# A change to a kernel

A Trainium2 kernel in raw Bass. Each change is traced through the code before it is run; then its result is given, and at the end why.

## The inputs

From the reference program:

~~~python
kernel_name = 'mk_lm_tower_d1_tok_ids512_r4_1aec15'
~~~

The reference program's inputs, by name, type and shape:

~~~text
x: int32 [8, 256]
fside_BSS_pre_trace: float32 [8, 256, 256]
fside_BSS_post_trace: float32 [8, 256, 256]
fside_BSS_attention: float32 [8, 256, 256]
L0_tok_latent_pre_weight: float32 [1, 256, 256]
L0_tok_latent_post_weight: float32 [1, 256, 256]
L0_tok_latent_pre_tau_s: float32 [1, 256, 256]
L0_tok_latent_post_tau_s: float32 [1, 256, 256]
L0_tok_v_w: float32 [128, 256]
L0_tok_v_b: float32 [128]
L0_attn_W_qkvb: float32 [1544, 128]
L0_attn_W_o: float32 [128, 512]
L0_attn_ln_g: float32 [128]
L0_attn_ln_b: float32 [128]
L0_ffn_and_w1: float32 [160, 160]
L0_ffn_and_b1: float32 [160]
L0_ffn_and_w2: float32 [160, 160]
L0_ffn_and_b2: float32 [160]
L0_ffn_or_w1: float32 [160, 160]
L0_ffn_or_b1: float32 [160]
L0_ffn_or_w2: float32 [160, 160]
L0_ffn_or_b2: float32 [160]
L0_ffn_xor_w1: float32 [160, 160]
L0_ffn_xor_b1: float32 [160]
L0_ffn_xor_w2: float32 [160, 160]
L0_ffn_xor_b2: float32 [160]
~~~

## The kernel

This version passes the check below. Parts that the changes do not touch are left out, as marked.

~~~python
from contextlib import ExitStack
import numpy as np
import concourse.bass as bass
from concourse import mybir
F32 = mybir.dt.float32
I32 = mybir.dt.int32
ALU = mybir.AluOpType
ACT = mybir.ActivationFunctionType
AX_X = mybir.AxisListType.X
P = 128
STEPS = 8
NEUR = 256
E = 128
HEADS, DH = 8, 64
NT = STEPS * NEUR // P
NPT = P // STEPS
HALVES = NEUR // P
SB = 2
CH = STEPS // SB
FEAT = 2 * 2 * DH
XW = 2 * DH + 2
QW = 4
NQ = P // 32
COMP = 2 * HEADS * STEPS + 3 * HEADS
OFF_SUM, OFF_BETA = 2 * HEADS * STEPS, 2 * HEADS * STEPS + 2 * HEADS
GE = 160
HID = 3 * GE
GIN = 8
DT = 0.001
EPS = 1e-5
ROUND = 12582912.0
C_ID, C_M16, C_M4, C_CAUS, C_RAMP, C_IOTA = 0, 128, 144, 148, 212, 276
C_ALL = 292
SOLVE_LINKS, BACK_LINKS = 41, 24
def av(t, off, *dims, parts=P, p0=0):
    a = t[:]
    step = a.ap[0][0]
    return bass.AP(a.tensor, a.offset + p0 * step + off, [[step, parts]] + [list(d) for d in dims])
def build(nc, spk_rows, spk_cols, pre, post, att, wpre, wpost, tpre, tpost, vwT, vb, wqkvT, woT, lng, lnb,
          w1, w2, b2, consts, out):
    ctx = ExitStack()
    with ctx:
        def sb(name, shape, dt=F32):
            return ctx.enter_context(nc.sbuf_tensor(name, shape, dt))
        def sem(name):
            return ctx.enter_context(nc.semaphore(name))
        cst = sb("cst", [P, C_ALL])
        X = sb("X", [P, 2, 2 * HEADS * XW])
        spk_i = X[:, 0, 0:STEPS * NEUR].bitcast(I32)
        vst = sb("vst", [P, NT * HEADS * DH])
# ... lines 51 to 57 left out
        F = sb("F", [P, 2, 2 * HEADS * FEAT])
# ... lines 59 to 65 left out
        wo = sb("wo", [P, 4, E])
        gam = sb("gam", [P, E])
# ... lines 68 to 71 left out
        hb_tok = sb("hb_tok", [P, NT * E])
        x_tok = sb("x_tok", [P, NT * E])
        xT = sb("xT", [P, NT * E])
        stat = sb("stat", [P, 4, 6])
        mv = sb("mv", [P, 2, 4, 2])
        veps = sb("veps", [P, 2, 4])
        rstd = sb("rstd", [P, 2, 4])
        mhalf = sb("mhalf", [P, 4])
        xs = sb("xs", [P, 2, P])
        FT = sb("FT", [P, HEADS, 2, 2, P])
# ... lines 82 to 91 left out
        nn = sb("nn", [P, STEPS * HEADS * STEPS])
        den = sb("den", [P, STEPS * HEADS])
        wc = sb("wc", [P, STEPS * HEADS * STEPS])
        wt = sb("wt", [P, 2, HEADS * STEPS])
        vs = sb("vs", [P, 2, HEADS * DH])
        wexp = sb("wexp", [P, 2, HEADS, P])
        oT = sb("oT", [P, 2, 4, P])
        xa = sb("xa", [P, 2 * E])
        xn = sb("xn", [P, 2 * E])
        h2 = sb("h2", [P, 2 * E])
        z = sb("z", [P, 2 * E])
        fin = sb("fin", [P, 2 * E])
        bits = sb("bits", [P, 2 * 64])
        top = sb("top", [P, 8])
        rem = sb("rem", [P, 8])
        U = sb("U", [P, 2, GIN])
        UT = sb("UT", [GIN, 2, P])
        w1s = sb("w1s", [GIN, 2, HID])
        w2s = sb("w2s", [P, HID])
        b2s = sb("b2s", [P, 3])
        junk = sb("junk", [P, 6, GE])
        opm = sb("opm", [P, 2, 3])
        nop = sb("nop", [P, 2, 3])
        anyop = sb("anyop", [P, 2])
        act2 = sb("act2", [P, 2])
        y = sb("y", [P, 12])
        res = sb("res", [P, 4])
        hot = sb("hot", [P, 64])
        comp_d = nc.dram_tensor("comp_scratch", (NT * P, COMP), F32, kind="Internal").ap()
        w_d = nc.dram_tensor("w_scratch", (NT * P, HEADS * STEPS), F32, kind="Internal").ap()
        pqk = ctx.enter_context(nc.psum_tensor("pqk", [P, 1024], F32))
        pv = ctx.enter_context(nc.psum_tensor("pv", [P, 512], F32))
        ptr = ctx.enter_context(nc.psum_tensor("ptr", [P, 2, 512], F32))
        pgr = ctx.enter_context(nc.psum_tensor("pgr", [P, 2, 512], F32))
        pms = ctx.enter_context(nc.psum_tensor("pms", [P, 512], F32))
        ident = cst[:, C_ID:C_ID + P]
        s_cst, s_tau, s_wgt, s_spk, s_w = (sem(n) for n in (
            "consts_in", "taus_in", "latent_weights_in", "spikes_in", "weights_in"))
        s_trace = [sem("trace_in0"), sem("trace_in1")]
        s_exp = sem("latent_exp_done")
# ... lines 132 to 140 left out
        s_f, s_ftr, s_fev = sem("features_ready"), sem("features_transposed"), sem("features_evacuated")
        s_gram, s_comp = sem("gram_ready"), sem("blocks_ready")
        s_cout = [sem("blocks_stored0"), sem("blocks_stored1")]
        s_cin, s_wc, s_wout = sem("blocks_loaded"), sem("mix_weights_solved"), sem("mix_weights_stored")
        s_bload, s_wexp = sem("back_tiles_loaded"), sem("mix_weights_expanded")
        s_oT, s_oTs, s_y, s_xa = sem("out_product"), sem("out_evacuated"), sem("wo_product"), sem("residual_added")
        s_bvar, s_brstd = sem("back_variance"), sem("back_rstd")
        s_u, s_ut, s_uts = sem("mlp_in_ready"), sem("mlp_in_transposed"), sem("mlp_in_evacuated")
        s_hid, s_mlp = sem("hidden_ready"), sem("hidden_used")
        s_res, s_out = sem("result_ready"), sem("result_stored")
        s_settled = sem("wait_carried")
        block = ctx.enter_context(nc.Block())
        def settled(eng):
            eng.sem_inc(s_settled, 1)
        @block.sync
        def _(sp):
            for credit_of, n in ((s_anew, 2), (s_atr, 2), (s_aev, 2), (s_hev, 2), (s_htr, 2), (s_htok, 2), (s_v, 2),
                                 (s_relu, 1), (s_vev, 1), (s_f, 32), (s_ftr, 16), (s_fev, 2), (s_comp, 2),
                                 (s_cout[0], 16), (s_cout[1], 16), (s_wc, 1), (s_wout, 16), (s_hb, 1), (s_xT, 1),
                                 (s_oT, 1), (s_y, 1), (s_oTs, 1), (s_wexp, 1), (s_xa, 1), (s_hid, 1), (s_ut, 1),
                                 (s_uts, 1), (s_mlp, 1), (s_out, 16)):
                sp.sem_inc(credit_of, n)
            sp.dma_start(lat[:, 2, :], tpre.rearrange("(f p) j -> p f j", p=P)).then_inc(s_tau, 16)
            sp.dma_start(lat[:, 3, :], tpost.rearrange("(f p) j -> p f j", p=P)).then_inc(s_tau, 16)
            sp.dma_start(lat[:, 0, :], wpre.rearrange("(f p) j -> p f j", p=P)).then_inc(s_wgt, 16)
            sp.dma_start(lat[:, 1, :], wpost.rearrange("(f p) j -> p f j", p=P)).then_inc(s_wgt, 16)
            with sp.Fori(0, HALVES) as hf:
                for k in range(CH):
                    sp.wait_ge(s_anew, hf * CH + k + 1)
                    settled(sp)
                    for n, src in enumerate((pre, post, att)):
                        sp.dma_start(trace[k % 2][n].rearrange("p (b j) -> p b j", b=SB),
                                     src[SB * k:SB * k + SB, bass.ds(hf * P, P), :].rearrange("b p j -> p b j")
                                     ).then_inc(s_trace[k % 2], 16)
            with sp.Fori(0, NT // 2) as m:
                t0 = m * 2
                for u in range(2):
                    sp.wait_ge(s_comp, t0 + (u + 1 + 2))
                    settled(sp)
                    sp.wait_ge(s_vev, t0 + (u + 1 + 1))
                    settled(sp)
                    sp.dma_start(comp_d[bass.ds((t0 + u) * P, P), :], comp[:, u, :]).then_inc(s_cout[u], 16)
            with sp.Fori(0, HALVES) as hf:
                for u in range(2):
                    sp.wait_ge(s_cout[u], hf * 64 + (64 + 16))
                    settled(sp)
                sp.wait_ge(s_wc, hf + 1)
                settled(sp)
                sp.dma_start(cc[:], comp_d[bass.ds(hf * (NT * P // 2), NT * P // 2), :].rearrange(
                    "(p s) c -> p (s c)", s=STEPS)).then_inc(s_cin, 16)
                sp.wait_ge(s_wc, hf + 2)
                settled(sp)
                sp.dma_start(w_d[bass.ds(hf * (NT * P // 2), NT * P // 2), :].rearrange(
                    "(p s) c -> p (s c)", s=STEPS), wc[:]).then_inc(s_wout, 16)
            sp.wait_ge(s_wout, 16 + 16 * HALVES)
            with sp.Fori(0, NT // 2) as pr:
                sp.wait_ge(s_wexp, pr * 2 + 1)
                settled(sp)
                sp.wait_ge(s_oT, pr * 2 + 1)
                settled(sp)
                for u in range(2):
                    sp.dma_start(wt[:, u, :], w_d[bass.ds((pr * 2 + u) * P, P), :]).then_inc(s_bload, 16)
                    sp.dma_start(vs[:, u, :], av(vst, (pr * 2 + u) * 512, [1, 512])).then_inc(s_bload, 16)
                sp.wait_ge(s_res, pr + 1)
                settled(sp)
                for u in range(2):
                    sp.dma_start(out[:, bass.ds((pr * 2 + u) * NPT, NPT), :].rearrange("t i e -> i t e"),
                                 fin[:, u * E:(u + 1) * E]).then_inc(s_out, 16)
            sp.wait_ge(s_out, 16 * NT + 16)
        @block.gpsimd
        def _(pool):
            pool.dma_start(spk_i, spk_rows.partition_broadcast(P)).then_inc(s_spk, 16)
            pool.dma_start(col_i[:], spk_cols.rearrange("(f p) b -> p f b", p=P)).then_inc(s_spk, 16)
            pool.dma_start(cst[:], consts).then_inc(s_cst, 16)
            pool.dma_start(vw[:], vwT.rearrange("(c p) e -> p c e", p=P)).then_inc(s_w, 16)
            pool.dma_start(vbias[:], vb).then_inc(s_w, 16)
            pool.dma_start(wqkv[:], wqkvT).then_inc(s_w, 16)
            pool.dma_start(wo[:], woT.rearrange("(c p) e -> p c e", p=P)).then_inc(s_w, 16)
            pool.dma_start(gam[:], lng.partition_broadcast(P)).then_inc(s_w, 16)
            pool.dma_start(bet[:], lnb.partition_broadcast(P)).then_inc(s_w, 16)
            pool.dma_start(w1s[:], w1.rearrange("r k n -> k r n")).then_inc(s_w, 16)
            pool.dma_start(w2s[:], w2.partition_broadcast(P)).then_inc(s_w, 16)
            pool.dma_start(b2s[:], b2.partition_broadcast(P)).then_inc(s_w, 16)
            pool.wait_ge(s_lat, 1)
            with pool.Fori(0, HALVES) as hf:
                for k in range(CH):
                    u = k % 2
                    c = hf * CH + k
                    pool.wait_ge(s_trace[u], hf * (48 * CH // 2) + 48 * (k // 2 + 1))
                    pool.wait_ge(s_anew, c + 1)
                    settled(pool)
                    nc.gpsimd.tensor_tensor(new_pre[u].rearrange("p (b j) -> p b j", b=SB),
                                            trace[u][0].rearrange("p (b j) -> p b j", b=SB),
                                            av(lat, hf * NEUR + 2 * 512, [0, SB], [1, NEUR]), ALU.mult)
                    nc.gpsimd.tensor_tensor(inc_pre[u].rearrange("p (b j) -> p b j", b=SB),
                                            av(spk_f, SB * k * NEUR, [NEUR, SB], [1, NEUR]),
                                            av(lat, hf * NEUR, [0, SB], [1, NEUR]), ALU.mult).then_inc(s_prod, 1)
                    pool.wait_ge(s_prod, c + 1)
                    nc.gpsimd.tensor_tensor(new_pre[u], new_pre[u], inc_pre[u], ALU.add)
                    nc.gpsimd.tensor_tensor(dec_post[u].rearrange("p (b j) -> p b j", b=SB),
                                            trace[u][1].rearrange("p (b j) -> p b j", b=SB),
                                            av(lat, hf * NEUR + 3 * 512, [0, SB], [1, NEUR]),
                                            ALU.mult).then_inc(s_pre, 1)
            pool.wait_ge(s_w, 16 * 9)
            with pool.Fori(0, 2) as m:
                g0 = m * 2
                for u in range(2):
                    pool.wait_ge(s_var, g0 + (u + 1))
                    nc.gpsimd.tensor_tensor(rstd[:, u, :], veps[:, u, :], mhalf[:], ALU.pow).then_inc(s_rstd, 1)
                    nc.gpsimd.tensor_tensor(av(hb_tok, (g0 + u) * 512, [E, 4], [1, E]),
                                            h_st[:, u, :].rearrange("p (t e) -> p t e", e=E),
                                            av(bet, 0, [0, 4], [1, E]), ALU.add).then_inc(s_hb, 1)
            with pool.Fori(0, NT // 2) as pr:
                pool.wait_ge(s_bload, pr * 64 + 64)
                for u in range(2):
                    pool.wait_ge(s_oT, pr * 2 + 1)
                    nc.gpsimd.tensor_tensor(wexp[:, u].rearrange("p h (i t) -> p h i t", t=STEPS),
                                            av(wt, u * 64, [STEPS, HEADS], [0, NPT], [1, STEPS]),
                                            av(cst, C_M16, [0, HEADS], [1, NPT], [0, STEPS]),
                                            ALU.mult).then_inc(s_wexp, 1)
                for n in range(2):
                    pool.wait_ge(s_bvar, pr * 2 + (n + 1))
                    nc.gpsimd.tensor_tensor(rstd[:, n, 0:2], veps[:, n, 0:2], mhalf[:, 0:2],
                                            ALU.pow).then_inc(s_brstd, 1)
        @block.scalar
        def _(act):
            act.wait_ge(s_tau, 32)
            nc.scalar.activation(lat[:, 2:4, :], lat[:, 2:4, :], ACT.Exp, scale=-1.0).then_inc(s_exp, 1)
            act.wait_ge(s_exp, 1)
            nc.scalar.activation(lat[:, 2:4, :], lat[:, 2:4, :], ACT.Exp, scale=-DT).then_inc(s_exp, 1)
            act.wait_ge(s_wgt, 32)
            nc.scalar.activation(lat[:, 0:2, :], lat[:, 0:2, :], ACT.Exp).then_inc(s_exp, 1)
            with act.Fori(0, HALVES) as hf:
                for k in range(CH):
                    act.wait_ge(s_atr, hf * CH + (k + 1 + 2))
                    for b in range(SB):
                        last = nc.scalar.activation(
# ... lines 278 to 293 left out
            def stage(t, u):
                act.wait_ge(s_v, t + 1)
                nc.scalar.activation(xs[:, u, :], av(xT, t * P, [1, P]), ACT.Copy).then_inc(s_xs, 1)
            def evacuate_qkv(t, u):
                act.wait_ge(s_qk, t + 1)
                act.wait_ge(s_f, t * 16 + 16)
                xv = X[:, u, :].rearrange("p (j w) -> p j w", w=XW)
                qk = pqk[:].rearrange("p (j d) -> p j d", d=DH)
                nc.scalar.activation(xv[:, :, 2:2 + DH], qk, ACT.Relu)
                nc.scalar.activation(xv[:, :, 2 + DH:XW], qk, ACT.Relu, scale=-1.0)
                nc.scalar.activation(xv[:, :, 0:2], qk[:, :, DH - 2:DH], ACT.Relu, scale=-1.0).then_inc(s_relu, 1)
                act.wait_ge(s_v, t + (1 + 2))
                nc.scalar.activation(av(vst, t * 512, [1, 512]), pv[:], ACT.Copy)
                act.wait_ge(s_cout[u], (t - u) * 8 + 16)
                nc.scalar.activation(comp[:, u, OFF_BETA:COMP], pms[:, 0:HEADS], ACT.Exp,
                                     scale=-1.0).then_inc(s_vev, 1)
            def evacuate_features(t):
                for h in range(HEADS):
                    act.wait_ge(s_ftr, t * 8 + (16 + h + 1))
                    nc.scalar.activation(FT[:, h].rearrange("p r q t -> p (r q t)"), ptr[:, h % 2, :],
                                         ACT.Copy).then_inc(s_fev, 1)
            act.wait_ge(s_xT, 4 + 1)
            stage(0, 0)
            stage(1, 1)
# ... lines 318 to 324 left out
            evacuate_qkv(NT - 1, 1)
            evacuate_features(NT - 2)
            evacuate_features(NT - 1)
            with act.Fori(0, NT // 2) as pr:
                for u in range(2):
                    act.wait_ge(s_oT, pr * 2 + (u + 2))
                    act.wait_ge(s_y, pr * 2 + 1)
                    nc.scalar.activation(oT[:, u].rearrange("p c t -> p (c t)"), ptr[:, u, :],
                                         ACT.Copy).then_inc(s_oTs, 1)
                act.wait_ge(s_ut, pr + 2)
                act.wait_ge(s_hid, pr * 2 + 1)
                nc.scalar.activation(UT[:].rearrange("k u t -> k (u t)"), pv[0:GIN, 0:2 * P],
                                     ACT.Copy).then_inc(s_uts, 1)
        @block.vector
        def _(dve):
            count = [0, 0]
            def link(ins):
                ins.then_inc(s_dve, 1)
                count[1] += 1
                dve.wait_ge(s_dve, count[0] + count[1])
            nc.vector.memset(mhalf[:], -0.5)
            nc.vector.memset(U[:], 1.0)
# ... lines 347 to 365 left out
                    def halves(out_, in0, col, in1, in0_fixed=None):
                        for b in range(SB):
                            js = slice(b * NEUR, (b + 1) * NEUR)
                            last = nc.vector.scalar_tensor_tensor(
                                out_[:, js], in0_fixed if in0_fixed is not None else in0[:, js],
                                av(col, hf * STEPS + SB * k + b, [1, 1]), in1[:, js], ALU.mult, ALU.add)
                        return last
# ... lines 373 to 469 left out
                def row(dst, coef, t, n, negate):
                    pr_ = av(prod, 0, [n * n, HEADS], [n, n], [1, n])
                    link(nc.vector.tensor_tensor(pr_, av(inv, 0, [8, HEADS], [1, n], [T3, n]),
                                                 av(coef, t * T3, [8, HEADS], [0, n], [1, n]), ALU.mult))
                    link(nc.vector.tensor_reduce(av(dst, t * T3, [8, HEADS], [1, n]), pr_, AX_X, ALU.add,
                                                 negate=negate))
# ... lines 476 to 487 left out
            assert count[1] - before == SOLVE_LINKS, count[1] - before
            count[:] = [0, before + SOLVE_LINKS * HALVES]
            def w2v(t):
                return t[:].rearrange("p (u e) -> p u e", u=2)
            before = count[1]
            with dve.Fori(0, NT // 2) as pr:
                count[0] = pr * BACK_LINKS
                def normalise(src, dst, n):
                    for u in range(2):
                        last = nc.vector.bn_stats(stat[:, u, :], src[:, u * E:(u + 1) * E])
                    link(last)
                    settled(dve)
                    for u in range(2):
                        last = nc.vector.bn_aggr(mv[:, 0, u, :], stat[:, u, :])
                    link(last)
                    nc.vector.tensor_scalar(veps[:, n, 0:2], mv[:, 0, 0:2, 1], EPS, None, ALU.add).then_inc(s_bvar, 1)
                    dve.wait_ge(s_brstd, pr * 2 + (n + 1))
                    for u in range(2):
                        last = nc.vector.tensor_scalar(dst[:, u * E:(u + 1) * E], src[:, u * E:(u + 1) * E],
                                                       mv[:, 0, u, 0:1], rstd[:, n, u:u + 1], ALU.subtract, ALU.mult)
                    link(last)
                dve.wait_ge(s_y, pr * 2 + 3)
                nc.vector.tensor_tensor(xa[:], av(x_tok, pr * 2 * E, [1, 2 * E]), pms[:, 0:2 * E],
                                        ALU.add).then_inc(s_xa, 1)
                dve.wait_ge(s_xa, pr + 2)
                normalise(xa, xn, 0)
                link(nc.vector.tensor_tensor(w2v(xn), w2v(xn), av(gam, 0, [0, 2], [1, E]), ALU.mult))
                link(nc.vector.tensor_tensor(h2[:], xn[:], av(hb_tok, pr * 2 * E, [1, 2 * E]), ALU.add))
                normalise(h2, z, 1)
                link(nc.vector.scalar_tensor_tensor(w2v(bits), av(z, 16, [E, 2], [1, 64]), 0.5,
                                                    av(cst, C_RAMP, [0, 2], [1, 64]), ALU.is_gt, ALU.mult))
                link(nc.vector.tensor_reduce(top[:], bits[:].rearrange("p (n b) -> p n b", b=16), AX_X, ALU.max))
                link(nc.vector.tensor_scalar(rem[:], top[:], -1.0, 16.0, ALU.mult, ALU.add))
                dve.wait_ge(s_ut, pr + 1)
                nc.vector.scalar_tensor_tensor(U[:, :, 0:4], top[:].rearrange("p (u n) -> p u n", u=2), 0.0,
                                               rem[:].rearrange("p (u n) -> p u n", u=2), ALU.is_gt, ALU.mult)
                nc.vector.tensor_copy(U[:, :, 4:7], av(z, 1, [E, 2], [1, 3])).then_inc(s_u, 1)
                link(nc.vector.tensor_scalar(opm[:], av(z, 1, [E, 2], [1, 3]), 0.5, None, ALU.is_gt))
                nc.vector.tensor_reduce(anyop[:], opm[:], AX_X, ALU.max)
                link(nc.vector.tensor_scalar(nop[:], opm[:], -1.0, 1.0, ALU.mult, ALU.add))
                nc.vector.tensor_tensor(opm[:, :, 1], opm[:, :, 1], nop[:, :, 0], ALU.mult)
                nc.vector.tensor_tensor(opm[:, :, 2], nop[:, :, 0], nop[:, :, 1], ALU.mult)
                link(nc.vector.tensor_scalar(act2[:], av(z, 0, [E, 2]), 0.5, 2.0, ALU.is_ge, ALU.mult))
                link(nc.vector.tensor_tensor(act2[:], act2[:], anyop[:], ALU.mult))
                for u in range(2):
                    dve.wait_ge(s_hid, pr * 2 + (u + 2))
                    for r in range(2):
                        for op in range(3):
                            last = nc.vector.scalar_tensor_tensor(
                                junk[:, r * 3 + op, :], pqk[:, r * 512 + op * GE:r * 512 + (op + 1) * GE], 0.0,
                                w2s[:, op * GE:(op + 1) * GE], ALU.max, ALU.mult,
                                accum_out=y[:, u * 6 + r * 3 + op:u * 6 + r * 3 + op + 1])
                    last.then_inc(s_mlp, 1)
                dve.wait_ge(s_mlp, pr * 2 + 3)
                link(nc.vector.tensor_tensor(y[:].rearrange("p (a o) -> p a o", o=3),
                                             y[:].rearrange("p (a o) -> p a o", o=3),
                                             av(b2s, 0, [0, 4], [1, 3]), ALU.add))
                link(nc.vector.tensor_tensor(y[:].rearrange("p (u r o) -> p u r o", r=2, o=3),
                                             y[:].rearrange("p (u r o) -> p u r o", r=2, o=3),
                                             av(opm, 0, [3, 2], [0, 2], [1, 3]), ALU.mult))
                link(nc.vector.tensor_reduce(res[:], y[:].rearrange("p (a o) -> p a o", o=3), AX_X, ALU.add))
                link(nc.vector.tensor_scalar(res[:], res[:], -1.0, 16.0, ALU.max, ALU.min))
                link(nc.vector.tensor_scalar(res[:], res[:], ROUND, ROUND, ALU.add, ALU.subtract))
                link(nc.vector.tensor_scalar(res[:], res[:], 0.0, 15.0, ALU.max, ALU.min))
                link(nc.vector.tensor_tensor(hot[:].rearrange("p (a k) -> p a k", k=16),
                                             av(cst, C_IOTA, [0, 4], [1, 16]), av(res, 0, [1, 4], [0, 16]),
                                             ALU.is_equal))
                link(nc.vector.tensor_tensor(w2v(hot), w2v(hot), av(act2, 0, [1, 2], [0, 32]), ALU.mult))
                link(nc.vector.tensor_tensor(av(z, 80, [E, 2], [1, 32]), av(z, 80, [E, 2], [1, 32]), w2v(hot), ALU.add))
                dve.wait_ge(s_out, pr * 32 + 16)
                nc.vector.tensor_tensor(fin[:], h2[:], z[:], ALU.add).then_inc(s_res, 1)
            assert count[1] - before == BACK_LINKS, count[1] - before
        @block.tensor
        def _(pe):
            mm, tr = nc.tensor.matmul, nc.tensor.transpose
            pe.wait_ge(s_cst, 16)
            with pe.Fori(0, HALVES) as hf:
                for k in range(CH):
                    c = hf * CH + k
                    pe.wait_ge(s_anew, c + (1 + 2))
                    pe.wait_ge(s_aev, c + 1)
                    for n in range(4):
                        last = tr(ptr[:, k % 2, n * P:(n + 1) * P], anew[k % 2][:, n * P:(n + 1) * P], ident)
                    last.then_inc(s_atr, 1)
            pe.wait_ge(s_aev, HALVES * CH + 2)
            pe.wait_ge(s_w, 16 * 9)
            with pe.Fori(0, 2) as m:
                g0 = m * 2
# ... lines 576 to 592 left out
            def project(t, u):
                pe.wait_ge(s_xs, t + 1)
                pe.wait_ge(s_relu, t + 1)
                for n in range(2):
                    last = mm(pqk[:, n * 512:(n + 1) * 512], xs[:, u, :], wqkv[:, n * 512:(n + 1) * 512],
                              start=True, stop=True)
                last.then_inc(s_qk, 1)
                pe.wait_ge(s_vev, t + 1)
                mm(pv[:], xs[:, u, :], wqkv[:, 1024:1536], start=True, stop=True)
                mm(pms[:, 0:HEADS], xs[:, u, :], wqkv[:, 1536:1544], start=True, stop=True).then_inc(s_v, 1)
# ... lines 603 to 612 left out
            def transpose_and_multiply(t, u):
                for h in range(HEADS):
                    pe.wait_ge(s_f, t * 16 + (32 + 2 * h + 2))
                    pe.wait_ge(s_fev, t * 8 + (h + 1))
                    for r in range(2):
                        for q in range(2):
                            src = (2 * h + q) * FEAT + r * 2 * DH
                            last = tr(ptr[:, h % 2, (2 * r + q) * P:(2 * r + q + 1) * P], F[:, u, src:src + P], ident)
                    last.then_inc(s_ftr, 1)
                    if h:
                        gram(t, u, h - 1)
                gram(t, u, HEADS - 1)
# ... lines 625 to 630 left out
            project(NT - 1, 1)
            transpose_and_multiply(NT - 2, 0)
            transpose_and_multiply(NT - 1, 1)
            with pe.Fori(0, NT // 2) as pr:
                for u in range(2):
                    pe.wait_ge(s_wexp, pr * 2 + (u + 2))
                    pe.wait_ge(s_oTs, pr * 2 + 1)
                    for h in range(HEADS):
                        p0 = DH * (h % 2)
                        last = mm(ptr[p0:p0 + DH, u, (h // 2) * P:(h // 2 + 1) * P], vs[:, u, h * DH:(h + 1) * DH],
                                  wexp[:, u, h, :], start=True, stop=True)
                    last.then_inc(s_oT, 1)
                pe.wait_ge(s_xa, pr + 1)
                for u in range(2):
                    pe.wait_ge(s_oTs, pr * 2 + (u + 2))
                    for c in range(4):
                        last = mm(pms[:, u * P:(u + 1) * P], oT[:, u, c, :], wo[:, c, :], start=(c == 0), stop=(c == 3))
                    last.then_inc(s_y, 1)
                pe.wait_ge(s_u, pr + 1)
                pe.wait_ge(s_uts, pr + 1)
                for u in range(2):
                    last = mm(pv[0:GIN, u * P:(u + 1) * P], U[:, u, :], ident, start=True, stop=True)
                last.then_inc(s_ut, 1)
                pe.wait_ge(s_uts, pr + 2)
                for u in range(2):
                    pe.wait_ge(s_mlp, pr * 2 + (u + 1))
                    for r in range(2):
                        last = mm(pqk[:, r * 512:r * 512 + HID], UT[:, u, :], w1s[:, r, :], start=True, stop=True)
                    last.then_inc(s_hid, 1)
def constants():
    c = np.zeros((P, C_ALL), np.float32)
    p = np.arange(P)
    c[p, C_ID + p] = 1
    c[p, C_M16 + p // STEPS] = 1
    c[p, C_M4 + p % 32 // STEPS] = 1
    t = np.arange(STEPS)
    c[:, C_CAUS:C_CAUS + 64] = (t[None, :] <= t[:, None]).astype(np.float32).reshape(-1)
    c[:, C_RAMP:C_RAMP + 64] = np.tile(16 - np.arange(16), 4)
    c[:, C_IOTA:C_IOTA + 16] = np.arange(16)
    return c
def kernel(**inputs):
# ... lines 672 to 697 left out
    args = [nc.dram_tensor(k, v.shape, mybir.dt.from_np(v.dtype), kind="ExternalInput").ap()
            for k, v in arrays.items()]
    out = nc.dram_tensor("out", (STEPS, NEUR, E), F32, kind="ExternalOutput").ap()
# ... lines 701 to 703 left out
~~~

## The check

Each version is built for the chip and then run in the instruction-level simulator with its race detector on. The run must end, and the outputs must be finite and agree with the reference within bounds. A version can fail by a data race, a semaphore race, a deadlock, NaN or inf, wrong values, a read of memory that it has not written, or a refusal by the build. The simulator fills memory that was never written with NaN and refuses most reads of bytes that still belong to an earlier tile.

## Change 1, to the kernel above

~~~diff
--- before.py
+++ after.py
@@ -31,6 +31,7 @@
 ROUND = 12582912.0
 C_ID, C_M16, C_M4, C_CAUS, C_RAMP, C_IOTA = 0, 128, 144, 148, 212, 276
 C_ALL = 292
+PAIRS = NT // 2
 SOLVE_LINKS, BACK_LINKS = 41, 24
 def av(t, off, *dims, parts=P, p0=0):
     a = t[:]
@@ -92,28 +93,30 @@
         nn = sb("nn", [P, STEPS * HEADS * STEPS])
         den = sb("den", [P, STEPS * HEADS])
         wc = sb("wc", [P, STEPS * HEADS * STEPS])
-        wt = sb("wt", [P, 2, HEADS * STEPS])
-        vs = sb("vs", [P, 2, HEADS * DH])
-        wexp = sb("wexp", [P, 2, HEADS, P])
-        oT = sb("oT", [P, 2, 4, P])
+        wt = sb("wt", [P, 2, 2, HEADS * STEPS])
+        wexp = X[:].rearrange("p u w -> p (u w)")[:, 0:4 * HEADS * P].rearrange("p (w u h t) -> p w u h t", w=2, u=2,
+                                                                               h=HEADS)
+        F_flat = F[:].rearrange("p u w -> p (u w)")
+        vs = F_flat[:, 0:2048].rearrange("p (w u n) -> p w u n", w=2, u=2)
+        oT = F_flat[:, 2048:4096].rearrange("p (w u c t) -> p w u c t", w=2, u=2, c=4)
+        junk = F_flat[:, 4096:4096 + 12 * GE].rearrange("p (n e) -> p n e", e=GE)
         xa = sb("xa", [P, 2 * E])
         xn = sb("xn", [P, 2 * E])
-        h2 = sb("h2", [P, 2 * E])
-        z = sb("z", [P, 2 * E])
-        fin = sb("fin", [P, 2 * E])
+        h2 = sb("h2", [P, 2, 2 * E])
+        z = sb("z", [P, 2, 2 * E])
+        fin = sb("fin", [P, 2, 2 * E])
         bits = sb("bits", [P, 2 * 64])
         top = sb("top", [P, 8])
         rem = sb("rem", [P, 8])
-        U = sb("U", [P, 2, GIN])
-        UT = sb("UT", [GIN, 2, P])
+        U = sb("U", [P, 2, 2, GIN])
+        UT = sb("UT", [GIN, 2, 2, P])
         w1s = sb("w1s", [GIN, 2, HID])
         w2s = sb("w2s", [P, HID])
         b2s = sb("b2s", [P, 3])
-        junk = sb("junk", [P, 6, GE])
-        opm = sb("opm", [P, 2, 3])
+        opm = sb("opm", [P, 2, 2, 3])
         nop = sb("nop", [P, 2, 3])
         anyop = sb("anyop", [P, 2])
-        act2 = sb("act2", [P, 2])
+        act2 = sb("act2", [P, 2, 2])
         y = sb("y", [P, 12])
         res = sb("res", [P, 4])
         hot = sb("hot", [P, 64])
@@ -125,6 +128,8 @@
         pgr = ctx.enter_context(nc.psum_tensor("pgr", [P, 2, 512], F32))
         pms = ctx.enter_context(nc.psum_tensor("pms", [P, 512], F32))
         ident = cst[:, C_ID:C_ID + P]
+        pback = [pms, pv]
+        phid = [pqk[:], pgr[:].rearrange("p u n -> p (u n)")]
         s_cst, s_tau, s_wgt, s_spk, s_w = (sem(n) for n in (
             "consts_in", "taus_in", "latent_weights_in", "spikes_in", "weights_in"))
         s_trace = [sem("trace_in0"), sem("trace_in1")]
@@ -142,12 +147,13 @@
         s_gram, s_comp = sem("gram_ready"), sem("blocks_ready")
         s_cout = [sem("blocks_stored0"), sem("blocks_stored1")]
         s_cin, s_wc, s_wout = sem("blocks_loaded"), sem("mix_weights_solved"), sem("mix_weights_stored")
-        s_bload, s_wexp = sem("back_tiles_loaded"), sem("mix_weights_expanded")
+        s_bload = [sem("back_tiles_loaded0"), sem("back_tiles_loaded1")]
+        s_wexp = sem("mix_weights_expanded")
         s_oT, s_oTs, s_y, s_xa = sem("out_product"), sem("out_evacuated"), sem("wo_product"), sem("residual_added")
         s_bvar, s_brstd = sem("back_variance"), sem("back_rstd")
         s_u, s_ut, s_uts = sem("mlp_in_ready"), sem("mlp_in_transposed"), sem("mlp_in_evacuated")
         s_hid, s_mlp = sem("hidden_ready"), sem("hidden_used")
-        s_res, s_out = sem("result_ready"), sem("result_stored")
+        s_res, s_out = sem("result_ready"), [sem("result_stored0"), sem("result_stored1")]
         s_settled = sem("wait_carried")
         block = ctx.enter_context(nc.Block())
         def settled(eng):
@@ -157,8 +163,8 @@
             for credit_of, n in ((s_anew, 2), (s_atr, 2), (s_aev, 2), (s_hev, 2), (s_htr, 2), (s_htok, 2), (s_v, 2),
                                  (s_relu, 1), (s_vev, 1), (s_f, 32), (s_ftr, 16), (s_fev, 2), (s_comp, 2),
                                  (s_cout[0], 16), (s_cout[1], 16), (s_wc, 1), (s_wout, 16), (s_hb, 1), (s_xT, 1),
-                                 (s_oT, 1), (s_y, 1), (s_oTs, 1), (s_wexp, 1), (s_xa, 1), (s_hid, 1), (s_ut, 1),
-                                 (s_uts, 1), (s_mlp, 1), (s_out, 16)):
+                                 (s_oT, 3), (s_y, 3), (s_oTs, 2), (s_wexp, 3), (s_xa, 2), (s_hid, 3), (s_ut, 2),
+                                 (s_uts, 2), (s_mlp, 2), (s_out[0], 32), (s_out[1], 32)):
                 sp.sem_inc(credit_of, n)
             sp.dma_start(lat[:, 2, :], tpre.rearrange("(f p) j -> p f j", p=P)).then_inc(s_tau, 16)
             sp.dma_start(lat[:, 3, :], tpost.rearrange("(f p) j -> p f j", p=P)).then_inc(s_tau, 16)
@@ -193,20 +199,32 @@
                 sp.dma_start(w_d[bass.ds(hf * (NT * P // 2), NT * P // 2), :].rearrange(
                     "(p s) c -> p (s c)", s=STEPS), wc[:]).then_inc(s_wout, 16)
             sp.wait_ge(s_wout, 16 + 16 * HALVES)
-            with sp.Fori(0, NT // 2) as pr:
-                sp.wait_ge(s_wexp, pr * 2 + 1)
+            def load(p, w):
+                sp.wait_ge(s_wexp, p * 2 + 1)
                 settled(sp)
-                sp.wait_ge(s_oT, pr * 2 + 1)
+                sp.wait_ge(s_oT, p * 2 + 1)
                 settled(sp)
                 for u in range(2):
-                    sp.dma_start(wt[:, u, :], w_d[bass.ds((pr * 2 + u) * P, P), :]).then_inc(s_bload, 16)
-                    sp.dma_start(vs[:, u, :], av(vst, (pr * 2 + u) * 512, [1, 512])).then_inc(s_bload, 16)
-                sp.wait_ge(s_res, pr + 1)
+                    sp.dma_start(wt[:, w, u, :], w_d[bass.ds((p * 2 + u) * P, P), :]).then_inc(s_bload[w], 16)
+                    sp.dma_start(vs[:, w, u, :], av(vst, (p * 2 + u) * 512, [1, 512])).then_inc(s_bload[w], 16)
+            def store(p, w):
+                sp.wait_ge(s_res, p + 1)
                 settled(sp)
                 for u in range(2):
-                    sp.dma_start(out[:, bass.ds((pr * 2 + u) * NPT, NPT), :].rearrange("t i e -> i t e"),
-                                 fin[:, u * E:(u + 1) * E]).then_inc(s_out, 16)
-            sp.wait_ge(s_out, 16 * NT + 16)
+                    sp.dma_start(out[:, bass.ds((p * 2 + u) * NPT, NPT), :].rearrange("t i e -> i t e"),
+                                 fin[:, w, u * E:(u + 1) * E]).then_inc(s_out[w], 16)
+            sp.wait_ge(s_f, 32 + 16 * NT)
+            sp.wait_ge(s_ftr, 16 + 8 * NT)
+            load(0, 0)
+            load(1, 1)
+            with sp.Fori(0, PAIRS // 2 - 1) as m:
+                for w in range(2):
+                    load(m * 2 + (w + 2), w)
+                    store(m * 2 + w, w)
+            store(PAIRS - 2, 0)
+            store(PAIRS - 1, 1)
+            for w in range(2):
+                sp.wait_ge(s_out[w], 32 + 16 * PAIRS)
         @block.gpsimd
         def _(pool):
             pool.dma_start(spk_i, spk_rows.partition_broadcast(P)).then_inc(s_spk, 16)
@@ -250,18 +268,29 @@
                     nc.gpsimd.tensor_tensor(av(hb_tok, (g0 + u) * 512, [E, 4], [1, E]),
                                             h_st[:, u, :].rearrange("p (t e) -> p t e", e=E),
                                             av(bet, 0, [0, 4], [1, E]), ALU.add).then_inc(s_hb, 1)
-            with pool.Fori(0, NT // 2) as pr:
-                pool.wait_ge(s_bload, pr * 64 + 64)
-                for u in range(2):
-                    pool.wait_ge(s_oT, pr * 2 + 1)
-                    nc.gpsimd.tensor_tensor(wexp[:, u].rearrange("p h (i t) -> p h i t", t=STEPS),
-                                            av(wt, u * 64, [STEPS, HEADS], [0, NPT], [1, STEPS]),
-                                            av(cst, C_M16, [0, HEADS], [1, NPT], [0, STEPS]),
-                                            ALU.mult).then_inc(s_wexp, 1)
+            def expand(p, w, u):
+                if u == 0:
+                    pool.wait_ge(s_bload[w], (p - w) * 32 + 64)
+                    pool.wait_ge(s_oT, p * 2 + 1)
+                nc.gpsimd.tensor_tensor(wexp[:, w, u].rearrange("p h (i t) -> p h i t", t=STEPS),
+                                        av(wt, (2 * w + u) * 64, [STEPS, HEADS], [0, NPT], [1, STEPS]),
+                                        av(cst, C_M16, [0, HEADS], [1, NPT], [0, STEPS]),
+                                        ALU.mult).then_inc(s_wexp, 1)
+            def power(p, n):
+                pool.wait_ge(s_bvar, p * 2 + (n + 1))
+                nc.gpsimd.tensor_tensor(rstd[:, n, 0:2], veps[:, n, 0:2], mhalf[:, 0:2], ALU.pow).then_inc(s_brstd, 1)
+            def expand_and_power(p, w):
                 for n in range(2):
-                    pool.wait_ge(s_bvar, pr * 2 + (n + 1))
-                    nc.gpsimd.tensor_tensor(rstd[:, n, 0:2], veps[:, n, 0:2], mhalf[:, 0:2],
-                                            ALU.pow).then_inc(s_brstd, 1)
+                    expand(p + 1, 1 - w, n)
+                    power(p, n)
+            expand(0, 0, 0)
+            expand(0, 0, 1)
+            with pool.Fori(0, PAIRS // 2 - 1) as m:
+                for w in range(2):
+                    expand_and_power(m * 2 + w, w)
+            expand_and_power(PAIRS - 2, 0)
+            power(PAIRS - 1, 0)
+            power(PAIRS - 1, 1)
         @block.scalar
         def _(act):
             act.wait_ge(s_tau, 32)
@@ -325,16 +354,25 @@
             evacuate_qkv(NT - 1, 1)
             evacuate_features(NT - 2)
             evacuate_features(NT - 1)
-            with act.Fori(0, NT // 2) as pr:
-                for u in range(2):
-                    act.wait_ge(s_oT, pr * 2 + (u + 2))
-                    act.wait_ge(s_y, pr * 2 + 1)
-                    nc.scalar.activation(oT[:, u].rearrange("p c t -> p (c t)"), ptr[:, u, :],
+            def evacuate_out(p, w):
+                for u in range(2):
+                    act.wait_ge(s_oT, p * 2 + (u + 1 + 3))
+                    act.wait_ge(s_y, p * 2 + 1)
+                    nc.scalar.activation(oT[:, w, u].rearrange("p c t -> p (c t)"), ptr[:, u, :],
                                          ACT.Copy).then_inc(s_oTs, 1)
-                act.wait_ge(s_ut, pr + 2)
-                act.wait_ge(s_hid, pr * 2 + 1)
-                nc.scalar.activation(UT[:].rearrange("k u t -> k (u t)"), pv[0:GIN, 0:2 * P],
+            def evacuate_mlp_in(p, w):
+                act.wait_ge(s_ut, p + (1 + 2))
+                act.wait_ge(s_hid, p * 2 + 1)
+                nc.scalar.activation(UT[:, w].rearrange("k u t -> k (u t)"), pback[w][0:GIN, 2 * P:4 * P],
                                      ACT.Copy).then_inc(s_uts, 1)
+            evacuate_out(0, 0)
+            with act.Fori(0, PAIRS // 2 - 1) as m:
+                for w in range(2):
+                    evacuate_out(m * 2 + (w + 1), 1 - w)
+                    evacuate_mlp_in(m * 2 + w, w)
+            evacuate_out(PAIRS - 1, 1)
+            evacuate_mlp_in(PAIRS - 2, 0)
+            evacuate_mlp_in(PAIRS - 1, 1)
         @block.vector
         def _(dve):
             count = [0, 0]
@@ -488,63 +526,70 @@
             assert count[1] - before == SOLVE_LINKS, count[1] - before
             count[:] = [0, before + SOLVE_LINKS * HALVES]
             def w2v(t):
-                return t[:].rearrange("p (u e) -> p u e", u=2)
-            before = count[1]
-            with dve.Fori(0, NT // 2) as pr:
-                count[0] = pr * BACK_LINKS
-                def normalise(src, dst, n):
-                    for u in range(2):
-                        last = nc.vector.bn_stats(stat[:, u, :], src[:, u * E:(u + 1) * E])
-                    link(last)
-                    settled(dve)
-                    for u in range(2):
-                        last = nc.vector.bn_aggr(mv[:, 0, u, :], stat[:, u, :])
-                    link(last)
-                    nc.vector.tensor_scalar(veps[:, n, 0:2], mv[:, 0, 0:2, 1], EPS, None, ALU.add).then_inc(s_bvar, 1)
-                    dve.wait_ge(s_brstd, pr * 2 + (n + 1))
-                    for u in range(2):
-                        last = nc.vector.tensor_scalar(dst[:, u * E:(u + 1) * E], src[:, u * E:(u + 1) * E],
-                                                       mv[:, 0, u, 0:1], rstd[:, n, u:u + 1], ALU.subtract, ALU.mult)
-                    link(last)
-                dve.wait_ge(s_y, pr * 2 + 3)
-                nc.vector.tensor_tensor(xa[:], av(x_tok, pr * 2 * E, [1, 2 * E]), pms[:, 0:2 * E],
+                return t.rearrange("p (u e) -> p u e", u=2)
+            def stats(src, n):
+                for u in range(2):
+                    last = nc.vector.bn_stats(stat[:, u, :], src[:, u * E:(u + 1) * E])
+                link(last)
+                settled(dve)
+                for u in range(2):
+                    last = nc.vector.bn_aggr(mv[:, n, u, :], stat[:, u, :])
+                link(last)
+                nc.vector.tensor_scalar(veps[:, n, 0:2], mv[:, n, 0:2, 1], EPS, None, ALU.add).then_inc(s_bvar, 1)
+            def normalise(src, dst, p, n):
+                dve.wait_ge(s_brstd, p * 2 + (n + 1))
+                for u in range(2):
+                    last = nc.vector.tensor_scalar(dst[:, u * E:(u + 1) * E], src[:, u * E:(u + 1) * E],
+                                                   mv[:, n, u, 0:1], rstd[:, n, u:u + 1], ALU.subtract, ALU.mult)
+                link(last)
+            def residual(p, w):
+                dve.wait_ge(s_y, p * 2 + (2 + 3))
+                nc.vector.tensor_tensor(xa[:], av(x_tok, p * 2 * E, [1, 2 * E]), pback[w][:, 0:2 * E],
                                         ALU.add).then_inc(s_xa, 1)
-                dve.wait_ge(s_xa, pr + 2)
-                normalise(xa, xn, 0)
-                link(nc.vector.tensor_tensor(w2v(xn), w2v(xn), av(gam, 0, [0, 2], [1, E]), ALU.mult))
-                link(nc.vector.tensor_tensor(h2[:], xn[:], av(hb_tok, pr * 2 * E, [1, 2 * E]), ALU.add))
-                normalise(h2, z, 1)
-                link(nc.vector.scalar_tensor_tensor(w2v(bits), av(z, 16, [E, 2], [1, 64]), 0.5,
+                dve.wait_ge(s_xa, p + (1 + 2))
+                stats(xa, 0)
+            def second_norm(p, w):
+                normalise(xa, xn, p, 0)
+                link(nc.vector.tensor_tensor(w2v(xn[:]), w2v(xn[:]), av(gam, 0, [0, 2], [1, E]), ALU.mult))
+                link(nc.vector.tensor_tensor(h2[:, w], xn[:], av(hb_tok, p * 2 * E, [1, 2 * E]), ALU.add))
+                stats(h2[:, w], 1)
+            def mlp_inputs(p, w):
+                normalise(h2[:, w], z[:, w], p, 1)
+                zw = w * 2 * E
+                link(nc.vector.scalar_tensor_tensor(w2v(bits[:]), av(z, zw + 16, [E, 2], [1, 64]), 0.5,
                                                     av(cst, C_RAMP, [0, 2], [1, 64]), ALU.is_gt, ALU.mult))
                 link(nc.vector.tensor_reduce(top[:], bits[:].rearrange("p (n b) -> p n b", b=16), AX_X, ALU.max))
                 link(nc.vector.tensor_scalar(rem[:], top[:], -1.0, 16.0, ALU.mult, ALU.add))
-                dve.wait_ge(s_ut, pr + 1)
-                nc.vector.scalar_tensor_tensor(U[:, :, 0:4], top[:].rearrange("p (u n) -> p u n", u=2), 0.0,
+                dve.wait_ge(s_ut, p + 1)
+                nc.vector.scalar_tensor_tensor(U[:, w, :, 0:4], top[:].rearrange("p (u n) -> p u n", u=2), 0.0,
                                                rem[:].rearrange("p (u n) -> p u n", u=2), ALU.is_gt, ALU.mult)
-                nc.vector.tensor_copy(U[:, :, 4:7], av(z, 1, [E, 2], [1, 3])).then_inc(s_u, 1)
-                link(nc.vector.tensor_scalar(opm[:], av(z, 1, [E, 2], [1, 3]), 0.5, None, ALU.is_gt))
-                nc.vector.tensor_reduce(anyop[:], opm[:], AX_X, ALU.max)
-                link(nc.vector.tensor_scalar(nop[:], opm[:], -1.0, 1.0, ALU.mult, ALU.add))
-                nc.vector.tensor_tensor(opm[:, :, 1], opm[:, :, 1], nop[:, :, 0], ALU.mult)
-                nc.vector.tensor_tensor(opm[:, :, 2], nop[:, :, 0], nop[:, :, 1], ALU.mult)
-                link(nc.vector.tensor_scalar(act2[:], av(z, 0, [E, 2]), 0.5, 2.0, ALU.is_ge, ALU.mult))
-                link(nc.vector.tensor_tensor(act2[:], act2[:], anyop[:], ALU.mult))
-                for u in range(2):
-                    dve.wait_ge(s_hid, pr * 2 + (u + 2))
-                    for r in range(2):
-                        for op in range(3):
-                            last = nc.vector.scalar_tensor_tensor(
-                                junk[:, r * 3 + op, :], pqk[:, r * 512 + op * GE:r * 512 + (op + 1) * GE], 0.0,
-                                w2s[:, op * GE:(op + 1) * GE], ALU.max, ALU.mult,
-                                accum_out=y[:, u * 6 + r * 3 + op:u * 6 + r * 3 + op + 1])
-                    last.then_inc(s_mlp, 1)
-                dve.wait_ge(s_mlp, pr * 2 + 3)
+                nc.vector.tensor_copy(U[:, w, :, 4:7], av(z, zw + 1, [E, 2], [1, 3])).then_inc(s_u, 1)
+                om = opm[:, w]
+                link(nc.vector.tensor_scalar(om, av(z, zw + 1, [E, 2], [1, 3]), 0.5, None, ALU.is_gt))
+                nc.vector.tensor_reduce(anyop[:], om, AX_X, ALU.max)
+                link(nc.vector.tensor_scalar(nop[:], om, -1.0, 1.0, ALU.mult, ALU.add))
+                nc.vector.tensor_tensor(om[:, :, 1], om[:, :, 1], nop[:, :, 0], ALU.mult)
+                nc.vector.tensor_tensor(om[:, :, 2], nop[:, :, 0], nop[:, :, 1], ALU.mult)
+                link(nc.vector.tensor_scalar(act2[:, w], av(z, zw, [E, 2]), 0.5, 2.0, ALU.is_ge, ALU.mult))
+                link(nc.vector.tensor_tensor(act2[:, w], act2[:, w], anyop[:], ALU.mult))
+            def second_layer(p, u):
+                dve.wait_ge(s_hid, p * 2 + (u + 1 + 3))
+                for r in range(2):
+                    for op in range(3):
+                        last = nc.vector.scalar_tensor_tensor(
+                            junk[:, u * 6 + r * 3 + op, :], phid[u][:, r * 512 + op * GE:r * 512 + (op + 1) * GE], 0.0,
+                            w2s[:, op * GE:(op + 1) * GE], ALU.max, ALU.mult,
+                            accum_out=y[:, u * 6 + r * 3 + op:u * 6 + r * 3 + op + 1])
+                last.then_inc(s_mlp, 1)
+            def finish(p, w):
+                zw = w * 2 * E
+                dve.wait_ge(s_mlp, p * 2 + (2 + 2))
                 link(nc.vector.tensor_tensor(y[:].rearrange("p (a o) -> p a o", o=3),
                                              y[:].rearrange("p (a o) -> p a o", o=3),
                                              av(b2s, 0, [0, 4], [1, 3]), ALU.add))
                 link(nc.vector.tensor_tensor(y[:].rearrange("p (u r o) -> p u r o", r=2, o=3),
                                              y[:].rearrange("p (u r o) -> p u r o", r=2, o=3),
-                                             av(opm, 0, [3, 2], [0, 2], [1, 3]), ALU.mult))
+                                             av(opm, w * 6, [3, 2], [0, 2], [1, 3]), ALU.mult))
                 link(nc.vector.tensor_reduce(res[:], y[:].rearrange("p (a o) -> p a o", o=3), AX_X, ALU.add))
                 link(nc.vector.tensor_scalar(res[:], res[:], -1.0, 16.0, ALU.max, ALU.min))
                 link(nc.vector.tensor_scalar(res[:], res[:], ROUND, ROUND, ALU.add, ALU.subtract))
@@ -552,11 +597,32 @@
                 link(nc.vector.tensor_tensor(hot[:].rearrange("p (a k) -> p a k", k=16),
                                              av(cst, C_IOTA, [0, 4], [1, 16]), av(res, 0, [1, 4], [0, 16]),
                                              ALU.is_equal))
-                link(nc.vector.tensor_tensor(w2v(hot), w2v(hot), av(act2, 0, [1, 2], [0, 32]), ALU.mult))
-                link(nc.vector.tensor_tensor(av(z, 80, [E, 2], [1, 32]), av(z, 80, [E, 2], [1, 32]), w2v(hot), ALU.add))
-                dve.wait_ge(s_out, pr * 32 + 16)
-                nc.vector.tensor_tensor(fin[:], h2[:], z[:], ALU.add).then_inc(s_res, 1)
-            assert count[1] - before == BACK_LINKS, count[1] - before
+                link(nc.vector.tensor_tensor(w2v(hot[:]), w2v(hot[:]), av(act2, w * 2, [1, 2], [0, 32]), ALU.mult))
+                zo = av(z, zw + 80, [E, 2], [1, 32])
+                link(nc.vector.tensor_tensor(zo, zo, w2v(hot[:]), ALU.add))
+                dve.wait_ge(s_out[w], (p - w) * 16 + 32)
+                nc.vector.tensor_tensor(fin[:, w], h2[:, w], z[:, w], ALU.add).then_inc(s_res, 1)
+            def back_and_finish(p, w):
+                residual(p, w)
+                second_layer(p - 1, 0)
+                second_norm(p, w)
+                second_layer(p - 1, 1)
+                mlp_inputs(p, w)
+                finish(p - 1, 1 - w)
+            residual(0, 0)
+            second_norm(0, 0)
+            mlp_inputs(0, 0)
+            before = count[1]
+            with dve.Fori(0, PAIRS // 2 - 1) as m:
+                count[0] = m * (2 * BACK_LINKS)
+                for w in range(2):
+                    back_and_finish(m * 2 + (w + 1), 1 - w)
+            assert count[1] - before == 2 * BACK_LINKS, count[1] - before
+            count[:] = [0, before + (PAIRS - 2) * BACK_LINKS]
+            back_and_finish(PAIRS - 1, 1)
+            for u in range(2):
+                second_layer(PAIRS - 1, u)
+            finish(PAIRS - 1, 1)
         @block.tensor
         def _(pe):
             mm, tr = nc.tensor.matmul, nc.tensor.transpose
@@ -631,32 +697,42 @@
             project(NT - 1, 1)
             transpose_and_multiply(NT - 2, 0)
             transpose_and_multiply(NT - 1, 1)
-            with pe.Fori(0, NT // 2) as pr:
-                for u in range(2):
-                    pe.wait_ge(s_wexp, pr * 2 + (u + 2))
-                    pe.wait_ge(s_oTs, pr * 2 + 1)
+            def mix_values(p, w):
+                for u in range(2):
+                    pe.wait_ge(s_wexp, p * 2 + (u + 1 + 3))
+                    pe.wait_ge(s_oTs, p * 2 + (u + 1))
                     for h in range(HEADS):
                         p0 = DH * (h % 2)
-                        last = mm(ptr[p0:p0 + DH, u, (h // 2) * P:(h // 2 + 1) * P], vs[:, u, h * DH:(h + 1) * DH],
-                                  wexp[:, u, h, :], start=True, stop=True)
+                        last = mm(ptr[p0:p0 + DH, u, (h // 2) * P:(h // 2 + 1) * P],
+                                  vs[:, w, u, h * DH:(h + 1) * DH], wexp[:, w, u, h, :], start=True, stop=True)
                     last.then_inc(s_oT, 1)
-                pe.wait_ge(s_xa, pr + 1)
-                for u in range(2):
-                    pe.wait_ge(s_oTs, pr * 2 + (u + 2))
+                pe.wait_ge(s_xa, p + 1)
+                pe.wait_ge(s_uts, p + 1)
+                for u in range(2):
+                    pe.wait_ge(s_oTs, p * 2 + (u + 1 + 2))
                     for c in range(4):
-                        last = mm(pms[:, u * P:(u + 1) * P], oT[:, u, c, :], wo[:, c, :], start=(c == 0), stop=(c == 3))
+                        last = mm(pback[w][:, u * P:(u + 1) * P], oT[:, w, u, c, :], wo[:, c, :], start=(c == 0),
+                                  stop=(c == 3))
                     last.then_inc(s_y, 1)
-                pe.wait_ge(s_u, pr + 1)
-                pe.wait_ge(s_uts, pr + 1)
-                for u in range(2):
-                    last = mm(pv[0:GIN, u * P:(u + 1) * P], U[:, u, :], ident, start=True, stop=True)
+            def first_layer(p, w):
+                pe.wait_ge(s_u, p + 1)
+                for u in range(2):
+                    last = mm(pback[w][0:GIN, (2 + u) * P:(3 + u) * P], U[:, w, u, :], ident, start=True, stop=True)
                 last.then_inc(s_ut, 1)
-                pe.wait_ge(s_uts, pr + 2)
-                for u in range(2):
-                    pe.wait_ge(s_mlp, pr * 2 + (u + 1))
+                pe.wait_ge(s_uts, p + (1 + 2))
+                for u in range(2):
+                    pe.wait_ge(s_mlp, p * 2 + (u + 1))
                     for r in range(2):
-                        last = mm(pqk[:, r * 512:r * 512 + HID], UT[:, u, :], w1s[:, r, :], start=True, stop=True)
+                        last = mm(phid[u][:, r * 512:r * 512 + HID], UT[:, w, u, :], w1s[:, r, :], start=True, stop=True)
                     last.then_inc(s_hid, 1)
+            mix_values(0, 0)
+            with pe.Fori(0, PAIRS // 2 - 1) as m:
+                for w in range(2):
+                    mix_values(m * 2 + (w + 1), 1 - w)
+                    first_layer(m * 2 + w, w)
+            mix_values(PAIRS - 1, 1)
+            first_layer(PAIRS - 2, 0)
+            first_layer(PAIRS - 1, 1)
 def constants():
     c = np.zeros((P, C_ALL), np.float32)
     p = np.arange(P)
~~~

### Trace

1. Hunks in order.
 - `PAIRS` = 8 (NT = 16).
 - `wt`, `h2`, `z`, `fin`, `U`, `UT`, `opm` and `act2` gain a parity index w.
 - `wexp` becomes a view of `X`; `vs`, `oT` and `junk` become views of `F`.
 - `pback = [pms, pv]`, `phid = [pqk, pgr]`. `s_bload` and `s_out` are split by parity, and credits change.
 - SP: `load`/`store`, with two new waits on `s_f` and `s_ftr`. Pool: `expand`/`power`. ACT: `evacuate_out`/`evacuate_mlp_in`.
 - DVE: the back section is split into stages and runs skewed by one pair. PE: `mix_values(p+1)` goes before `first_layer(p)`.

2. Views. `X` holds 2·16·130 = 4160 floats and `wexp` takes 4·8·128 = 4096. `F` holds 2·16·256 = 8192: `vs` 0..2048, `oT` 2048..4096, `junk` 4096..6016. There is no overlap, and all are F32. SBUF use shrinks: about 5056 floats go away and about 900 arrive. `UT[:, w]` is [8,2,128], against `pback[w][0:GIN, 256:512]`, also 8 by 256. The offsets agree: `av(wt, (2 * w + u) * 64)`, `opm` at w·6, `act2` at w·2, `z` at w·256.

3. Can the views hit live `X` or `F`? SP waits `s_f >= 32 + 256 = 288`. PE's last feature wait is 15·16+32+16 = 288, so the number is reachable. `s_ftr >= 144` equals ACT's last wait, 120+16+8. The `vs` DMAs follow both. Pool writes `wexp` only after `s_bload`, hence after all features. ACT writes `oT` after `s_oT`, which comes from matmuls behind every transpose; PE matmuls complete in program order by the Trainium skill's TensorE page. DVE's first `junk` write follows a wait on `s_y`, also behind the transposes. The feature code is left out; its counts are fixed by these printed waits.

4. Loads. `load(p)` waits `s_wexp >= 2p+1` with 3 credits: p=0 needs 1, p=1 needs 3, p=2 needs 5 (both expands of pair 0), p=7 needs 15 (through pair 5). `s_oT` has the same numbers and frees `vs[w]`. Each load adds 64 to its own `s_bload[w]`; `(p - w) * 32 + 64` gives 64, 64, 128, 128, up to 256. Could DMAs of two loads share a count? Load p+2 is issued only after `expand(p)`, which waited for the full 64. The DMA page's warning about two in flight on one semaphore is met.

5. PE and ACT on `ptr` and `oT`. `s_wexp >= 2p+u+4` is credit 3 plus the expand (p,u). `s_oTs >= 2p+u+1`, credit 2, means evacuation (p-1,u) is done, so `ptr[:, u]` is free bank by bank. At p=0 the bank was last read by the feature evacuation; its results passed through the gram, the blocks, `comp_d`, the solve and `w_d` before `s_wexp` rises. ACT's `s_oT >= 2p+u+4` and `s_y >= 2p+1` (mix p-2 complete) protect `oT[w]`. `wexp[w]` is protected by `s_oT >= 2p+1`.

6. Banks `pms`/`pv`, where the two halves now serve different products. Can DVE read the low half while PE writes the high half? `first_layer(p)` waits `s_u >= p+1`, raised after `residual(p)`. Can ACT read the high half while PE writes the low half for p+2? `mix_values(p+2)` waits `s_uts >= p+3` = credit 2 plus evacuation p, and `s_xa >= p+3` = residual p done. Both close. `start=True` in the high half clears bits only after the low groups have ended and been read. The early readers of `pv` and `pms` are behind SP's `s_vev` waits.

7. Hidden banks. `s_mlp >= 2p+u+1`, credit 2, needs `second_layer(p-1,u)`; the u=0 and u=1 banks are now disjoint. `pgr` is first rewritten after `s_u`, raised by DVE after its block reads. DVE waits `s_hid >= 2p+u+4`, credit 3; ACT waits `s_hid >= 2p+1`, freeing `UT[w]` from p-2. `s_ut >= p+1` frees `U[w]`, `s_ut >= p+3` marks the product. U's column 7 keeps 1.0 in both parities through `memset(U[:], 1.0)`.

8. DVE links. residual 2, second_norm 1+1+1+2 = 5, mlp_inputs 1+3+4 = 8, finish 9: 24 = `BACK_LINKS`. The prologue's 15 are in `before`; the loop makes 48 per trip over 3 trips, 144 = (PAIRS-2)·24. The last body continues correctly from there.

9. DVE data. `s_xa >= p+3` is 2 credits plus residual p. `stat` is rewritten only after a linked `bn_aggr`; `mv[:, n]` keeps both norms apart. `s_bvar` rises 2p+1 and 2p+2 in that order, matching `power`. `y` is read after `s_mlp >= 2p+4`, and `finish(p-1)` consumes it before `second_layer(p,0)`. Does `mlp_inputs(p)` overwrite what `finish(p-1)` reads? `opm`, `act2`, `z` and `h2` lie in the other parity; `anyop` and `nop` are already consumed. The accumulator outputs have six columns per u, twelve in all.

10. Stores. `s_out[w] >= (p-w)·16+32`: p=0 32, p=2 64, p=7 128; each store adds 32. The final value 32+16·8 = 160 is four stores plus the credit. Two stores on one semaphore never overlap, because `fin[:, w]` is rewritten only after the earlier one.

11. Deadlock. First trips: mix 0, residual 0, then Pool does expand(1,0), power(0,0), expand(1,1), power(0,1). PE does mix 1, first 0. DVE `back(1)` needs `power(1,0)`, behind `expand(2,0,0)`, which needs `load(2)`; that needs only expand 0 and mix 0. SP then does `store(0)`, satisfied at the end of `back(1)`, before `load(3)`, which Pool first wants for power(2,0) in `back(2)`. Middle trip p=4: Pool wants load 5, behind store 2, finished in `back(3)`. ACT: `evacuate_out(5)` needs mix 3's products and mix 5's, and PE's mix 5 waits only on evacuation of mlp input 3, earlier on ACT. Tail: SP loads reach 7 and stores reach 5, then 6 and 7; PE mix 7, first 6, first 7; ACT out 7, inputs 6 and 7; DVE back 7, layers, finish 7. There is no cycle.

12. Carried waits and operands. In `load` and `store` each wait has `settled(sp)` before the DMA; the new `s_f` and `s_ftr` waits stand before those on the in-order SP queue. `w2v` now takes an AP, and every printed call passes one. Each DVE instruction has at most one PSUM input, Pool touches only SBUF, and each matmul output fits one bank (480 ≤ 512).

13. Weighing. No fault was found. The riskiest new access is reuse of `F` and `X` under late feature work, closed by `sp.wait_ge(s_f, 32 + 16 * NT)` and `sp.wait_ge(s_ftr, 16 + 8 * NT)`; next is the shared `pback` bank, closed by `pe.wait_ge(s_uts, p + 1)`. The forecast is a pass.

Verdict before the run: it passes the check (chance of passing: 88 in 100).

### Result

The version passed the check.

## Why change 1 passed

A near version failed with a data race:

~~~text
RaceCondition: Single-core race (core 0)
WRITE(junk) without proper synchronization with prior op WRITE(junk) which is DVE instruction #912, but this WRITE is only synchronized with DVE instructions through #910.
Prior Instruction I-2050 : DVE TensorScalarPtr wait:S[hidden_ready]>=18 out=[dt.float32@junk_set:[[960, 128], [1, 160]], dt.float32@y_set:[[12, 128], [1, 1]]] in=[dt.float32@pqk_set:[[1024, 128], [1, 160]], 0, dt.float32@w2s_set:[[480, 128], [1, 160]]] op0=AluOpType.max reverse0=False op1=AluOpType.mult reverse1=False apply_transpose=False is_tensor_scalar_addr=False is_scalar_tensor_tensor=True is_tensor_tensor_scan=False negate_second_output=False 
[cut]
~~~

From that version to this one:

~~~diff
--- before.py
+++ after.py
@@ -100,4 +100,5 @@
         vs = F_flat[:, 0:2048].rearrange("p (w u n) -> p w u n", w=2, u=2)
         oT = F_flat[:, 2048:4096].rearrange("p (w u c t) -> p w u c t", w=2, u=2, c=4)
+        junk = F_flat[:, 4096:4096 + 12 * GE].rearrange("p (n e) -> p n e", e=GE)
         xa = sb("xa", [P, 2 * E])
         xn = sb("xn", [P, 2 * E])
@@ -113,5 +114,4 @@
         w2s = sb("w2s", [P, HID])
         b2s = sb("b2s", [P, 3])
-        junk = sb("junk", [P, 6, GE])
         opm = sb("opm", [P, 2, 2, 3])
         nop = sb("nop", [P, 2, 3])
@@ -578,5 +578,5 @@
                     for op in range(3):
                         last = nc.vector.scalar_tensor_tensor(
-                            junk[:, r * 3 + op, :], phid[u][:, r * 512 + op * GE:r * 512 + (op + 1) * GE], 0.0,
+                            junk[:, u * 6 + r * 3 + op, :], phid[u][:, r * 512 + op * GE:r * 512 + (op + 1) * GE], 0.0,
                             w2s[:, op * GE:(op + 1) * GE], ALU.max, ALU.mult,
                             accum_out=y[:, u * 6 + r * 3 + op:u * 6 + r * 3 + op + 1])
~~~

It could most easily break at `junk`, the discarded main output of `second_layer`. The tail runs `second_layer(PAIRS - 1, u)` for both u with no `link` between. In the near version both calls write the same six slots.

The message fixes one side: `hidden_ready>=18` is 2·7+0+4, so the prior write is pair 7, u=0; the `pqk` and `y` operands at offset 0 make it r=0, op=0. The later write is likely slot 0 of pair 7, u=1.

The old kernel also had six slots. There PE waited `s_mlp, pr * 2 + (u + 1)` with one credit before refilling the only `pqk`, so `s_hid` for u=1 implied that u=0 had ended. With `phid` and two credits, that implication is gone.

The version keeps the writes apart with `junk[:, u * 6 + r * 3 + op, :]` in a view of `12 * GE`. Reuse across pairs is ordered by `dve.wait_ge(s_mlp, p * 2 + (2 + 2))` in `finish`. In the earlier bodies, the links of `second_norm` lie between the two calls.

The rule comes from the message: two writes of the same bytes on DVE need a wait or an explicit drain between them, whatever the program order. No printed code reads `junk`, so harm on a chip is unlikely (not run).

The trace in hindsight. The forecast was right. No step decided the `junk` case: step 2 sizes it and step 7 finds the hidden banks disjoint, but none asks what orders two writes of one slot. Step 9 counts only the twelve `y` columns.
Step 2, "about 900 arrive", is false: 128 + 3·256 + 16 + 256 + 6 + 2 = 1176 floats, still below 5056.
Step 11, "PE's mix 5 waits only on evacuation of mlp input 3", is false: it also waits on `s_wexp`, `s_oTs` and `s_xa >= 6`; no cycle follows.
Step 3 rests partly on left-out feature code. The pass settles, in the simulator, its doubts on view reuse, shared `pback` banks and deadlock.

To carry over. When one PSUM buffer becomes two and a credit is added, list each scratch output that the old wait chain also ordered, including write-only ones, and check the unlinked calls in the tail.
